# A change to a kernel

A Trainium2 kernel in raw Bass. Each change is traced through the code before it is run; then its result is given, and at the end why.

## The inputs

From the reference program:

~~~python
kernel_name = 'mk_prb_d1_jaxref_r4_9ba0bd'
~~~

The reference program's inputs, by name, type and shape:

~~~text
L0_attn_hidden_states: float32 [1, 2048, 512]
L0_attn_Wq: float32 [512, 384]
L0_attn_Wk: float32 [512, 384]
L0_attn_Wv: float32 [512, 768]
L0_attn_Wa: float32 [512, 6]
L0_attn_Wb: float32 [512, 6]
L0_attn_Wg: float32 [512, 768]
L0_attn_Wo: float32 [768, 512]
L0_attn_conv_wq: float32 [384, 4]
L0_attn_conv_wk: float32 [384, 4]
L0_attn_conv_wv: float32 [768, 4]
L0_attn_A_log: float32 [6]
L0_attn_dt_bias: float32 [6]
L0_attn_norm_weight: float32 [128]
L0_ffn_gate_cp: float32 [8134]
L0_ffn_up_cp: float32 [8134]
L0_ffn_down_cp: float32 [8134]
~~~

## The kernel

This version passes the check below. Parts that the changes do not touch are left out, as marked.

~~~python
import concourse.bass as bass
from concourse import mybir
from contextlib import ExitStack
import numpy as np
F32 = mybir.dt.float32
F16 = mybir.dt.float16
BF16 = mybir.dt.bfloat16
U8 = mybir.dt.uint8
ALU = mybir.AluOpType
ACT = mybir.ActivationFunctionType
T_ALL, D = 2048, 512
HB = D // 128
ST = 512
# ... lines 14 to 17 left out
NPAIR = NH // 2
# ... lines 19 to 26 left out
IB = INTER // 128
SUB = 32
NSUB = CH // SUB
NINST = NSUB * NCH * NH
W_SCALE = 64.0
# ... lines 32 to 34 left out
MID = 64
NW = 8
# ... lines 37 to 61 left out
def group_shapes(knot, start, powers, step):
# ... lines 63 to 66 left out
    for g in range(IB):
        for b in range(HB):
# ... lines 69 to 78 left out
            for e, j in enumerate(single):
                basis[j, b, g, b, 8 + e], sample[g, b, e] = 1.0, j
            turn[g, b] = high[0]
    basis = basis.reshape(128, HB, NP, 128).transpose(0, 2, 1, 3).reshape(128, NP * HB * 128) * W_SCALE
    hi = basis.astype(np.float16)
    tables = np.concatenate([sample.ravel(), ((sample - MID) * step).ravel(), turn.ravel()])
    return dict(basis_hi=hi, basis_lo=(basis - hi).astype(np.float16), tables=tables.astype(np.float32),
                gknot=np.ascontiguousarray(kn[member].transpose(1, 0, 2)).astype(np.float32).reshape(128, IB * HB),
# ... lines 87 to 102 left out
        self.at, self.n = at, 0
# ... lines 104 to 106 left out
def bank_uses():
# ... lines 108 to 114 left out
    order += [(i % 2, u) for i, u in enumerate(ring)] + [(2, ("sums",)), (4, ("ab",))]
# ... lines 116 to 143 left out
class Preparation:
    def __init__(self, nc, A, scr, P, sb, sem, stage, spline, split):
        self.nc, self.A, self.scr, self.P = nc, A, scr, P
# ... lines 147 to 150 left out
        def part(width):
# ... lines 152 to 154 left out
        self.ctrl = part(5 * n).rearrange("p (m k r) -> p m k r", m=3, k=5)
        self.co = part(6 * n).rearrange("p (k m a r) -> p k m a r", k=3, m=3, a=2)
        self.t1, self.t2 = (part(2 * n).rearrange("p (m a r) -> p m a r", m=3, a=2) for _ in range(2))
        self.frac = part(2 * NCR).rearrange("p (a r) -> p a r", a=2)
# ... lines 159 to 161 left out
        self.staged = [sem(f"staged{i}") for i in range(NSTG)]
        self.ab_in, self.small_in, self.hi_done, self.lo_done = sem("ab_in"), sem("small_in"), sem("hi_done"), sem("lo_done")
        self.const_made, self.padded, self.gathered = sem("const_made"), sem("padded"), sem("gathered")
        self.ctrl_in, self.sp_step, self.coef_out = sem("ctrl_in"), sem("sp_step"), sem("coef_out")
        self.nw_ready, self.nega_ready, self.coef_hi, self.coef_lo = (
            sem("nw_ready"), sem("nega_ready"), sem("coef_hi"), sem("coef_lo"))
        self.cleared = sem("cleared")
        self.pieces = [(A.Wk, 0, 0), (A.Wq, 0, KD)]
        self.pieces += [(A.Wg, 384 * i, 2 * KD + VD + 384 * i) for i in range(2)]
        self.pieces += [(A.Wv, 384 * i, 2 * KD + 384 * i) for i in range(2)]
    def parts(self, i):
        P = self.P
# ... lines 174 to 183 left out
    def load_piece(self, eng, i):
        if i >= NSTG:
            eng.wait_ge(self.lo_done, self.count(i - NSTG))
        if i < len(self.pieces):
            w, c0, _ = self.pieces[i]
            src = w.rearrange("(b p) n -> p b n", p=128)[:, :, c0:c0 + 384]
        else:
            h0 = 3 * (i - len(self.pieces))
            src = self.A.Wo.rearrange("(h p) n -> p h n", p=128)[:, h0:h0 + 3, :]
        eng.dma_start(self.parts(i)[0], src).then_inc(self.staged[i % NSTG], 16)
    def load_decay_weights(self, sp):
        sp.dma_start(self.ab_stage[:, :, 0:NH], self.A.Wa.rearrange("(b p) n -> p b n", p=128)).then_inc(self.ab_in, 16)
        sp.dma_start(self.ab_stage[:, :, NH:2 * NH], self.A.Wb.rearrange("(b p) n -> p b n", p=128)).then_inc(self.ab_in, 16)
    def load_small(self, sp):
        A, P, small_in = self.A, self.P, self.small_in
        sp.dma_start(P.dtb[:], A.dt_bias.partition_broadcast(128)).then_inc(small_in, 16)
        sp.dma_start(P.nega[:], A.A_log.partition_broadcast(128)).then_inc(small_in, 16)
        for b in range(NPAIR):
            for which, w in enumerate((A.cwk, A.cwq)):
                sp.dma_start(P.taps[:, NPAIR * which + b, :], w[128 * b:128 * b + 128, :]).then_inc(small_in, 16)
        sp.dma_start(P.taps[:, NQK:NBLK, :], A.cwv.rearrange("(b p) t -> p b t", p=128)).then_inc(small_in, 16)
        sp.dma_start(self.nw[:], A.nw.rearrange("(p a) -> p a", a=1)).then_inc(small_in, 16)
        sp.dma_start(self.frac[:, 0, :], A.frac).then_inc(small_in, 16)
    SMALL = 16 * (2 + 2 * NPAIR + 3)
    def pad_control_points(self, sp):
        A, scr, padded = self.A, self.scr, self.padded
        for m, cp in enumerate((A.gate_cp, A.up_cp, A.down_cp)):
# ... lines 211 to 215 left out
    def gather_control_points(self, sp):
        scr, runs = self.scr, self.A.runs
        sp.wait_ge(self.padded, 12 * 16)
        for c0, c1, j0 in runs:
            src = bass.AP(tensor=scr.pad.tensor, offset=scr.pad.offset + j0,
                          ap=[[NCP + 3, 3], [1, 5], [1, c1 - c0]])
            sp.dma_start(scr.ctrl[:, :, c0:c1], src, allow_slow_non_contiguous=c1 - c0 == 1).then_inc(self.gathered, 16)
# ... lines 223 to 225 left out
    def store_coefficients(self, sp):
        sp.wait_ge(self.coef_lo, 1)
        sp.dma_start(self.scr.rows.rearrange("(q i) n -> q (i n)", q=128), self.rows).then_inc(self.coef_out, 16)
        for a in range(2):
            for part in range(2):
                sp.dma_start(self.scr.coef[part, :, a, :].rearrange("k (q r) -> q k r", r=NCR),
                             self.dsp[:, part, 4 * a:4 * a + 4, :]).then_inc(self.coef_out, 16)
    COEF_OUT = 16 * (1 + 4)
    def decay_weights_high(self, act):
        act.wait_ge(self.ab_in, 32)
        self.nc.scalar.activation(self.P.wab_hi[:], self.ab_stage[:], ACT.Copy, scale=W_SCALE).then_inc(self.hi_done, 1)
    def piece_high(self, act, i):
        act.wait_ge(self.staged[i % NSTG], 16 * (i // NSTG + 1))
        src, hi, _ = self.parts(i)
        if i == len(self.pieces):
            act.wait_ge(self.small_in, self.SMALL)
            self.nc.scalar.activation(self.nw_s[:], self.nw[:], ACT.Copy, scale=W_SCALE).then_inc(self.nw_ready, 1)
            act.wait_ge(self.nw_ready, 1)
        scale = W_SCALE if i < len(self.pieces) else self.nw_s[:]
        self.nc.scalar.activation(hi, src, ACT.Copy, scale=scale).then_inc(self.hi_done, 1)
    def decay_rates(self, act):
        P = self.P
# ... lines 248 to 250 left out
        self.nc.scalar.activation(P.nega[:], P.nega[:], ACT.Copy, scale=-1.0).then_inc(self.nega_ready, 1)
    def decay_weights_low(self, dve):
        dve.wait_ge(self.hi_done, 3)
        self.nc.vector.scalar_tensor_tensor(out=self.P.wab_lo[:], in0=self.ab_stage[:], scalar=W_SCALE, in1=self.P.wab_hi[:],
                                            op0=ALU.mult, op1=ALU.subtract).then_inc(self.lo_done, 1)
    def piece_low(self, dve, i):
        dve.wait_ge(self.hi_done, self.count(i))
        src, hi, lo = self.parts(i)
        scale = W_SCALE if i < len(self.pieces) else self.nw_s[:]
        self.nc.vector.scalar_tensor_tensor(out=lo, in0=src, scalar=scale, in1=hi,
                                            op0=ALU.mult, op1=ALU.subtract).then_inc(self.lo_done, 1)
    def spline_coefficients(self, dve):
# ... lines 263 to 276 left out
        link(nc.vector.tensor_tensor(t1, p1, p2, ALU.subtract))
        link(nc.vector.tensor_tensor(t2, p3, p0, ALU.subtract))
        link(nc.vector.tensor_scalar(t2, t2, 0.5, None, ALU.mult))
        link(stt(out=c3, in0=t1, scalar=1.5, in1=t2, op0=ALU.mult, op1=ALU.add))
        link(nc.vector.tensor_tensor(t2, p2, p0, ALU.subtract))
# ... lines 282 to 297 left out
        nc.vector.tensor_scalar(hi, exact, W_SCALE, None, ALU.mult).then_inc(self.coef_hi, 1)
        dve.wait_ge(self.coef_hi, 1)
        stt(out=lo, in0=exact, scalar=W_SCALE, in1=hi, op0=ALU.mult, op1=ALU.subtract).then_inc(self.coef_lo, 1)
# ... lines 301 to 328 left out
def attend(nc, A, scr, P, nst=NST):
    uses, per = bank_uses()
    with ExitStack() as ctx:
        def sb(name, shape, dt=F32):
            return ctx.enter_context(nc.sbuf_tensor(name, shape, dt))
        def sem(name):
            return ctx.enter_context(nc.semaphore(name))
# ... lines 336 to 380 left out
        full = [sem(f"full{i}") for i in range(8)]
        done = [sem(f"done{i}") for i in range(8)]
        x_in, ln_step, ln_stats, ln_rstd, xn_ready = sem("x_in"), sem("ln_step"), sem("ln_stats"), sem("ln_rstd"), sem("xn_ready")
        xhi_ready, spilled = sem("xhi_ready"), sem("spilled")
        ab_ready, ab_exp, ab_ln, g_ready = sem("ab_ready"), sem("ab_exp"), sem("ab_ln"), sem("g_ready")
        dve_step, t32_step = sem("dve_step"), sem("t32_step")
        halo_used, raw_ready, cv_ready, silu_done, sq_ready = (
            sem("halo_used"), sem("raw_ready"), sem("cv_ready"), sem("silu_done"), sem("sq_ready"))
        dec_ready, nk_ready, ks_ready = sem("dec_ready"), sem("nk_ready"), sem("ks_ready")
        gm_ready, a_masked = sem("gm_ready"), sem("a_masked")
        taps_ready, tap_step, v_conv = sem("taps_ready"), sem("tap_step"), sem("v_conv")
        b_out, b_in, t_out, tt_out, tbd_in, w_in = (sem(n) for n in ("b_out", "b_in", "t_out", "tt_out", "tbd_in", "w_in"))
        ss_ready, t6_ready, rn_ready, og_ready, oghi_ready = (
            sem("ss_ready"), sem("t6_ready"), sem("rn_ready"), sem("og_ready"), sem("oghi_ready"))
        xr_in = [sem(f"xr_in{i}") for i in range(2)]
        y_out = [sem(f"y_out{i}") for i in range(2)]
        prep = Preparation(nc, A, scr, P, sb, sem,
# ... lines 398 to 400 left out
        late_full, late_done = sem("late_full"), sem("late_done")
# ... lines 402 to 405 left out
        x_v = A.x.rearrange("(s t p) d -> s p t d", t=NCH, p=128)
        y_v = scr.y.rearrange("(s t p) d -> s t p d", t=NCH, p=128)
        xr_v = A.x.rearrange("(s t p) d -> s t p d", t=NCH, p=128)
# ... lines 409 to 419 left out
        def _(pe):
# ... lines 421 to 425 left out
            def split_product(out, w_hi, w_lo, x_hi_, x_lo_, swap, first=True, last=True):
                todo = ((w_hi, x_hi_), (w_hi, x_lo_), (w_lo, x_hi_))
                for i, (w, xx) in enumerate(todo):
# ... lines 429 to 470 left out
            def token_sums(s):
# ... lines 472 to 474 left out
                for i, mask in enumerate((P.upto, P.after, P.ones)):
# ... lines 476 to 485 left out
            def chunk_scores(s, c):
# ... lines 487 to 492 left out
                for p, heads in enumerate(KQ_HEADS):
                    ps, f = claim(("KQ", c, p), s)
                    for k, h in enumerate(heads):
# ... lines 496 to 672 left out
        def _(dve):
# ... lines 674 to 680 left out
            def ln_moments(s):
# ... lines 682 to 686 left out
                link_ln(v.tensor_tensor(ln_d[:], stats[:, :, 1], stats[:, :, 4], ALU.subtract), 2)
# ... lines 688 to 693 left out
            def ln_apply(s):
                dve.wait_ge(ln_rstd, s.val(1, 1))
                for t in range(NCH):
                    v.tensor_scalar(xb[:, t, :], xb[:, t, :], mv[:, t, 0:1], rstd[:, t:t + 1],
                                    ALU.subtract, ALU.mult).then_inc(xn_ready, 1)
            def xn_parts(s, tiles):
                for t in tiles:
# ... lines 701 to 703 left out
                    v.tensor_tensor(x_lo[:, :, cols], ps[:].rearrange("p (b c) -> p b c", b=HB), x_hi[:, :, cols],
                                    ALU.subtract).then_inc(d, 1)
# ... lines 706 to 709 left out
            def decays(s):
# ... lines 711 to 714 left out
                link(v.scalar_tensor_tensor(out=z[:], in0=ab[:, :, 0:NH], scalar=1.0 / W_SCALE,
                                            in1=P.dtb[:].unsqueeze(1).broadcast_to([128, NCH, NH]), op0=ALU.mult, op1=ALU.add))
                link(v.tensor_scalar(nb[:], ab[:, :, NH:2 * NH], -1.0 / W_SCALE, None, ALU.mult))
# ... lines 718 to 725 left out
            def convolve(s, blocks):
                for i in range(TAPS):
                    for n in blocks:
# ... lines 729 to 732 left out
                        src = raw[:, n % 3, i:i + ST]
                        out = cv[:, n % 2, :]
                        w = P.taps[:, n, i:i + 1]
                        if i == 0:
                            ins = v.tensor_scalar(out, src, w, None, ALU.mult)
                        else:
                            dve.wait_ge(dve_step, last[n])
                            ins = v.scalar_tensor_tensor(out=out, in0=src, scalar=w, in1=out, op0=ALU.mult, op1=ALU.add)
# ... lines 741 to 757 left out
            def query_scales(s):
# ... lines 759 to 761 left out
                v.tensor_scalar(eq[:], ps[:, 0:NCHH], DK * EPS / W_SCALE ** 2, None, ALU.mult).then_inc(d, 1)
# ... lines 763 to 767 left out
            def scores(s, c):
                for hf in range(2):
                    ready(dve, ("D", c, hf), s)
                for p, heads in enumerate(KQ_HEADS):
# ... lines 772 to 774 left out
                    for k, h in enumerate(heads):
# ... lines 776 to 781 left out
            def invert_blocks(s):
# ... lines 783 to 793 left out
                half = SUB // 2
                done_to = [ones, ones]
                for j in range(SUB - 1):
                    n = SUB - 1 - j
                    todo = []
                    for k in range(2):
                        c0, c1 = half * k, min(half * (k + 1), j + 1)
                        if c0 < c1:
                            prod = tmp[:, half * half * k:half * half * k + n * (c1 - c0)]
# ... lines 803 to 808 left out
                    for k, c0, c1, prod in todo:
                        dve.wait_ge(t32_step, done_to[k])
                        rest = tv[:, j + 1:SUB, c0:c1]
                        done_to[k] = step(v.tensor_tensor(rest, rest, prod, ALU.subtract))
# ... lines 813 to 819 left out
            def solve(s):
                dve.wait_ge(v_conv, s.val(NV, NV - 1))
                for k in range(NCH + 3):
# ... lines 823 to 829 left out
                    if 0 <= c < NCH:
                        filled(dve, ("Y", c), s)
                        ps, d = out_of(("Y", c))
                        v.tensor_tensor(T1[:, c % 2, :, :], Tbd[0:64, NH * c:NH * c + NH, 0:64], heads64(ps, 0),
                                        ALU.subtract).then_inc(d, 1)
                        for hf in range(2):
# ... lines 836 to 838 left out
                            v.tensor_tensor(ws, ws, heads3(ps), ALU.subtract).then_inc(d, 1)
                    c = k - 3
                    if 0 <= c < NCH:
# ... lines 842 to 846 left out
                        v.tensor_tensor(w, w, heads64(ps, 0), ALU.subtract).then_inc(d, 1)
# ... lines 848 to 873 left out
            def mean_squares(s, c):
                dve.wait_ge(ss_ready, s.val(NCH, c + 1))
                v.scalar_tensor_tensor(out=t6[:, c % 2, :], in0=ss[:, c % 2, :], scalar=1.0 / (DV * W_SCALE ** 2),
# ... lines 877 to 884 left out
            def og_part(s, c):
                for hf in range(2):
# ... lines 887 to 889 left out
                    v.tensor_tensor(og_lo[:, hs, :], heads3(ps), og_hi[:, hs, :], ALU.subtract).then_inc(d, 1)
            def residual(s, c):
# ... lines 892 to 898 left out
                v.scalar_tensor_tensor(out=xr[:, c % 2, :], in0=ps[:], scalar=W_SCALE ** -2, in1=xr[:, c % 2, :],
# ... lines 900 to 982 left out
        def _(act):
            sc = nc.scalar
            def xn_high(s, tiles):
                if not s.first() and tiles[0] == 0:
                    act.wait_ge(spilled, s.val(32, 0))
                for t in tiles:
                    filled(act, ("ln", t), s)
                    ps, _ = out_of(("ln", t))
                    sc.activation(x_hi[:, :, CH * t:CH * t + CH], ps[:].rearrange("p (b c) -> p b c", b=HB),
                                  ACT.Copy).then_inc(xhi_ready, 1)
            def decays(s):
                act.wait_ge(ab_ready, s.val(1, 1))
                sc.activation(e1[:], az[:], ACT.Exp, scale=-1.0).then_inc(ab_exp, 1)
                sc.activation(eb[:], nb[:], ACT.Exp).then_inc(ab_exp, 1)
                act.wait_ge(ab_exp, s.val(2, 1))
                sc.activation(ln1[:], e1[:], ACT.Ln, bias=P.ones[:, 0:1]).then_inc(ab_ln, 1)
            def gates(s, c, h):
# ... lines 1000 to 1004 left out
                sc.activation(gate[:, c, 384 * h:384 * h + 384], ps[:, 0:384], ACT.Silu, scale=1.0 / W_SCALE).then_inc(d, 1)
            def raw_out(s, n):
# ... lines 1007 to 1015 left out
                sc.activation(raw[:, n % 3, TAPS - 1:], ps[:], ACT.Copy, scale=1.0 / W_SCALE).then_inc(d, 1)
            def v_taps(s, n):
# ... lines 1018 to 1027 left out
                for t in range(TAPS):
                    dst = cv[:, n % 2, :] if t == 0 else tap_products[i % 2][:, t - 1, :]
                    ins = sc.activation(dst, raw[:, n % 3, t:t + ST], ACT.Copy, scale=P.taps[:, n, t:t + 1])
                ins.then_inc(taps_ready, 1)
            def v_tokens(s, n):
# ... lines 1033 to 1037 left out
                for c in range(NCH):
                    ins = sc.activation(V[:, c, n, :], ps[:, 128 * c:128 * c + 128], ACT.Copy, scale=nk[:, ch(c, n):ch(c, n) + 1])
                ins.then_inc(d, 1)
            def silu(s, n):
# ... lines 1042 to 1049 left out
                sc.activation(dst, cv[:, n % 2, :], ACT.Silu).then_inc(silu_done, 1)
            def decay_exps(s):
                ready(act, ("sums",), s)
                tot = sums[:, 2 * NCHH:3 * NCHH].rearrange("p (c b r) -> p c b r", c=NCH, r=2)
                sc.activation(gam[:], sums[:, 0:NCHH], ACT.Exp).then_inc(dec_ready, 1)
                sc.activation(suf[:], sums[:, NCHH:2 * NCHH], ACT.Exp).then_inc(dec_ready, 1)
                for r in range(2):
                    rows = slice(DK * r, DK * r + DK)
                    sc.activation(gC[rows, :, :], tot[rows, :, :, r], ACT.Exp).then_inc(dec_ready, 1)
            def pair_exps(s, c):
                if c:
                    ready(act, ("KQ", c - 1, len(KQ_HEADS) - 1), s)
                for hf in range(2):
# ... lines 1063 to 1065 left out
                    sc.activation(E[:, hf:NH:2, :], ps[:, 0:HALF].rearrange("p (h c) -> p h c", h=3), ACT.Exp).then_inc(d, 1)
            def local(s):
# ... lines 1068 to 1097 left out
                for c in range(NCH):
# ... lines 1099 to 1102 left out
                    sc.activation(X2s[:, c % 2, :, :], ps[:, 0:64 * NH].rearrange("p (h c) -> p h c", h=NH), ACT.Copy).then_inc(d, 1)
            def q_state(s, c):
                for hf in range(2):
# ... lines 1106 to 1108 left out
                    for h in range(hf, NH, 2):
                        ins = sc.activation(O[:, c % 2, h, :], ps[:, 128 * (h // 2):128 * (h // 2) + 128], ACT.Copy,
                                            scale=gam[:, ch(c, h):ch(c, h) + 1])
                    ins.then_inc(d, 1)
            def updates(s, c):
                for hf in range(2):
# ... lines 1115 to 1117 left out
                    sc.activation(U[:, hf:NH:2, :], ps[:, 0:HALF].rearrange("p (h d) -> p h d", h=3), ACT.Copy).then_inc(d, 1)
            def squares(s, c):
                if c:
                    act.wait_ge(ss_ready, s.val(NCH, c))
                for h in range(NH):
                    if h < 2:
                        ready(act, ("AU", c, h), s)
                    ins = sc.activation(junk[:, h, :], O[:, c % 2, h, :], ACT.Square, accum_out=ss[:, c % 2, h:h + 1])
                ins.then_inc(ss_ready, 1)
            def og_high(s, c):
                for hf in range(2):
# ... lines 1129 to 1131 left out
                    sc.activation(og_hi[:, hf:NH:2, :], ps[:, 0:HALF].rearrange("p (h c) -> p h c", h=3),
                                  ACT.Copy).then_inc(oghi_ready, 1)
# ... lines 1134 to 1169 left out
        def _(pool):
            g_ = nc.gpsimd
            def ln_scale(s):
                pool.wait_ge(ln_stats, s.val(1, 1))
                g_.tensor_tensor(out=rstd[:], in0=mv[:, :, 1], in1=P.mhalf[:, 0:NCH], op=ALU.pow).then_inc(ln_rstd, 1)
# ... lines 1175 to 1179 left out
            def norm_scale(s, c):
                pool.wait_ge(t6_ready, s.val(NCH, c + 1))
                g_.tensor_tensor(out=rn[:, c % 2, :], in0=t6[:, c % 2, :], in1=P.mhalf[:, 0:NH], op=ALU.pow).then_inc(rn_ready, 1)
            def halo(s, n):
                ready(pool, ("blk", n), s)
                g_.tensor_tensor(out=raw[:, n % 3, 0:TAPS - 1], in0=P.halo[:, n, :], in1=P.zeros[:], op=ALU.add).then_inc(halo_used, 1)
                pool.wait_ge(halo_used, s.val(NBLK, n + 1))
                g_.tensor_tensor(out=P.halo[:, n, :], in0=raw[:, n % 3, ST:ST + TAPS - 1], in1=P.zeros[:], op=ALU.add).then_inc(raw_ready, 1)
            def add_taps(s, n):
# ... lines 1189 to 1191 left out
                g_.tensor_tensor(out=c, in0=c, in1=tp[:, 0, :], op=ALU.add).then_inc(tap_step, 1)
                g_.tensor_tensor(out=tp[:, 1, :], in0=tp[:, 1, :], in1=tp[:, 2, :], op=ALU.add).then_inc(tap_step, 1)
                pool.wait_ge(tap_step, s.val(2 * NV, 2 * i + 2))
                g_.tensor_tensor(out=c, in0=c, in1=tp[:, 1, :], op=ALU.add).then_inc(v_conv, 1)
            def square(s, n):
                pool.wait_ge(silu_done, s.val(NBLK, n + 1))
                src = kq[:, n % NPAIR, n // NPAIR, :]
                g_.tensor_tensor(out=square_of(n), in0=src, in1=src, op=ALU.mult).then_inc(sq_ready, 1)
            def masked_g(s, c):
                if c:
                    filled(pool, ("D", c - 1, 1), s)
                g_.tensor_tensor(out=gm[:], in0=P.upto[:].unsqueeze(1).broadcast_to([128, NH, CH]),
                                 in1=g[:, c, :].unsqueeze(2).broadcast_to([128, NH, CH]), op=ALU.mult).then_inc(gm_ready, 1)
            def mask_weights(s, c):
                ready(pool, ("KQ", c, len(KQ_HEADS) - 1), s)
                a = BA[:, 1, NH * c:NH * c + NH, :]
                g_.tensor_tensor(out=a, in0=a, in1=P.upto[:].unsqueeze(1).broadcast_to([128, NH, CH]),
                                 op=ALU.mult).then_inc(a_masked, 1)
            def local(s):
# ... lines 1211 to 1219 left out
                g_.tensor_tensor(out=nk[:], in0=sums[:, 3 * NCHH:4 * NCHH], in1=P.phalf[:, 0:NCHH],
# ... lines 1221 to 1239 left out
            g_.memset(Tbd[:], 0.0)
            g_.memset(W[:], 0.0).then_inc(prep.cleared, 1)
            with pool.Fori(0, nst - 1) as r:
# ... lines 1243 to 1249 left out
                g_.memset(W[:], 0.0)
# ... lines 1251 to 1326 left out
def feed(nc, A, scr, nst=NST):
    with ExitStack() as ctx:
        def sb(name, shape, dt=F32):
            return ctx.enter_context(nc.sbuf_tensor(name, shape, dt))
        def sem(name):
            return ctx.enter_context(nc.semaphore(name))
        GC = NCOL // IB
        NG = IB * HB
        b_hi = sb("b_hi", [128, NP, HB, 128], F16)
        b_lo = sb("b_lo", [128, NP, HB, 128], F16)
        c_hi = sb("c_hi", [128, 2, IB, 128], F16)
        c_lo = sb("c_lo", [128, 2, IB, 128], F16)
# ... lines 1339 to 1343 left out
        it = sb("it", [128, 2, IB, ST], F16)
# ... lines 1345 to 1347 left out
        def part(width):
            nonlocal used
            used += width
            return room[:, used - width:used]
        cg = part(IB * ROW)
        cf = part(2 * NG * NF).rearrange("p (m c f) -> p m c f", m=2, f=NF)
        early = part(2 * NG * NW).rearrange("p (m c e) -> p m c e", m=2, e=NW)
        tables = part(NG * (2 * NW + 1))
        gknot = part(NG)
        past = part(NG * NW // 4).bitcast(U8).rearrange("p (c e) -> p c e", e=NW)
        before = part(NG * NW // 4).bitcast(U8).rearrange("p (c e) -> p c e", e=NW)
        cubic = cg.rearrange("p (c m a k) -> p c m a k", m=3, a=2, k=4)
        sample, offset = (tables[:, NG * NW * i:NG * NW * (i + 1)].rearrange("p (c e) -> p c e", e=NW) for i in range(2))
        turn = tables[:, 2 * NG * NW:]
        sg = sb("sg", [128, 2, ST])
        hh = sb("hh", [128, 2, ST])
        yr = sb("yr", [128, 2, D])
        wt = sb("wt", [128, 2, GC])
        later_in = sb("later_in", [128, NCOL // 4], mybir.dt.uint32)
        later = later_in[:].bitcast(U8).rearrange("p (i c) -> p i c", c=GC)
        member = sb("member", [128, IB], mybir.dt.uint32)
        ident = sb("fident", [128, 128])
        pow_in = sb("pow_in", [12, 128])
        coef = dw[0:12].rearrange("p i a d -> p (i a d)").rearrange("p (a i c) -> p a i c", a=2, c=GC)
        powers = sb("powers", [12, 128], F16)
        pg = [ctx.enter_context(nc.psum_tensor(f"pg{i}", [128, 512], F32)) for i in range(2)]
        pu = [ctx.enter_context(nc.psum_tensor(f"pu{i}", [128, 512], F32)) for i in range(2)]
        pf = [ctx.enter_context(nc.psum_tensor(f"pf{i}", [128, 512], F32)) for i in range(2)]
        pd = [ctx.enter_context(nc.psum_tensor(f"pd{i}", [128, 512], F32)) for i in range(2)]
        const_in, member_in, tables_in = sem("const_in"), sem("member_in"), sem("tables_in")
        basis_in = [sem(f"basis_in{k}") for k in range(4)]
        x_in, y_in, y_out = sem("fx_in"), [sem(f"y_in{i}") for i in range(2)], [sem(f"out{i}") for i in range(2)]
        coef_in = [sem(f"coef_in{k}") for k in range(4)]
        poly_made, first_copied, picked, w_hi_made, w_made = (
            sem("poly_made"), sem("first_copied"), sem("picked"), sem("w_hi_made"), sem("w_made"))
# ... lines 1383 to 1389 stand in the diff
        down_made, down_read = sem("down_made"), sem("down_read")
        powers_ready = sem("powers_ready")
        block = ctx.enter_context(nc.Block())
        y_v = scr.y.rearrange("(s t p) d -> s t p d", t=NCH, p=128)
        o_v = A.out.rearrange("(n p) d -> n p d", p=128)
        HORNER = 6
        EARLY_STEPS = 2 * (1 + HORNER) + HORNER
# ... lines 1397 to 1407 stand in the diff
        def by_block(t):
            return t.rearrange("p (o b) -> p b o", b=IB)
        def at_samples(out, m, a, ops, k, link):
            c = [cubic[:, :, m, a, n:n + 1].broadcast_to([128, NG, NW]) for n in range(4)]
            link(ops.tensor_tensor(out, c[3] if k == 0 else out, offset, ALU.mult))
            link(ops.tensor_tensor(out, out, c[2 - k], ALU.add))
        @block.sync
        def _(sp):
            def load_coef(k):
                cols, blocks = slice(NCOL // 4 * k, NCOL // 4 * (k + 1)), slice(IB // 4 * k, IB // 4 * (k + 1))
                for row, part in ((0, 0), (4, 0), (8, 1)):
                    sp.dma_start(coef[row:row + 4, :, blocks, :].rearrange("k a i c -> k a (i c)"),
                                 scr.coef[part, :, :, cols]).then_inc(coef_in[k], 16)
                words = slice(NCOL // 16 * k, NCOL // 16 * (k + 1))
                sp.dma_start(later_in[:, words], A.later[:, words]).then_inc(coef_in[k], 16)
            def load_x(s):
                if not s.first():
                    sp.wait_ge(feat_made, s.val(NP, 0))
                sp.dma_start(x_hi[:].rearrange("p b c -> p (b c)"), scr.xh[s.idx()]).then_inc(x_in, 16)
                sp.dma_start(x_lo[:].rearrange("p b c -> p (b c)"), scr.xl[s.idx()]).then_inc(x_in, 16)
            def store(s):
                for t in range(NCH):
                    sp.wait_ge(down_read, s.val(NCH, t + 1))
                    sp.dma_start(o_v[s.val(NCH, t)], yr[:, t % 2, :]).then_inc(y_out[t % 2], 16)
            load_coef(0)
            load_x(At(None, 0))
            for k in range(1, 4):
                load_coef(k)
            load_x(At(None, 1))
            sp.wait_ge(w_made, IB)
            for k in range(4):
                bs = slice(IB // 4 * k, IB // 4 * (k + 1))
                sp.dma_start(scr.down.rearrange("(b p) n -> p b n", p=128)[:, bs, :],
                             dn[:, bs].rearrange("p b a n -> p b (a n)")).then_inc(down_stored, 16)
            load_x(At(None, 2))
            store(At(None, 0))
            with sp.Fori(0, nst - 3) as r:
                load_x(At(r, 3))
                store(At(r, 1))
            store(At(None, nst - 2))
            store(At(None, nst - 1))
            for i in range(2):
                sp.wait_ge(y_out[i], 16 * NCH // 2 * nst)
        @block.gpsimd
        def _(pool):
            g_ = nc.gpsimd
            def load_y(s, t):
                if not (s.first() and t < 2):
                    pool.wait_ge(y_out[t % 2], s.val(16 * NCH // 2, 16 * (t // 2)))
                pool.dma_start(yr[:, t % 2, :], y_v[s.idx(), t]).then_inc(y_in[t % 2], 16)
            def gather(out, g, src, arrived):
                pool.indirect_dma_start(out, None, src, bass.IndirectOffsetOnAxis(ap=member[:, g:g + 1], axis=0)
                                        ).then_inc(arrived, 16)
            pool.wait_ge(member_in, 16)
            for g in range(IB):
                gather(cg[:, ROW * g:ROW * (g + 1)], g, scr.rows, cubics_in)
            g_.memset(ident[:], 0.0).then_inc(ident_made, 1)
            pool.wait_ge(ident_made, 1)
            g_.affine_select(out=ident[:], in_=ident[:], compare_op=ALU.not_equal, fill=1.0, base=0,
                             pattern=[[-1, 128]], channel_multiplier=1).then_inc(ident_made, 1)
            pool.wait_ge(tables_in, 32)
            pool.wait_ge(cubics_in, 16 * IB)
            step = 0
            def link(ins):
                nonlocal step
                step += 1
                ins.then_inc(early_step, 1)
                pool.wait_ge(early_step, step)
            for m in range(2):
                link(g_.tensor_copy(cf[:, m, :, 0:4], cubic[:, :, m, 0, :]))
                for k in range(3):
                    at_samples(early[:, m], m, 0, g_, k, link)
# ... lines 1480 to 1485 stand in the diff
            for t in range(NCH):
                load_y(At(None, 0), t)
            with pool.Fori(0, nst - 2) as r:
                for t in range(NCH):
                    load_y(At(r, 1), t)
            for t in range(NCH):
                load_y(At(None, nst - 1), t)
        @block.tensor
        def _(pe):
            def polynomial(q):
                if q % 4 == 0:
                    pe.wait_ge(coef_in[q // 4], 64)
                if q >= 2:
                    pe.wait_ge(picked, q - 1)
                for a, ps in enumerate((pg, pu)):
                    ins = nc.tensor.matmul(ps[q % 2][:], powers[:], coef[:, a, q, :], start=True, stop=True)
                ins.then_inc(poly_made, 1)
            def features(s, k):
                if not (s.first() and k < 2):
                    pe.wait_ge(feat_ready, s.val(NP, k - 1))
                if s.first() and k % 2 == 0:
                    pe.wait_ge(basis_in[k // 2], 32)
                ps = pf[k % 2]
                for hb in range(HB):
                    f_h, f_l = b_hi[:, k, hb, :], b_lo[:, k, hb, :]
                    nc.tensor.matmul(ps[:], f_h, x_hi[:, hb, :], start=hb == 0, stop=False)
                    nc.tensor.matmul(ps[:], f_h, x_lo[:, hb, :], start=False, stop=False)
                    ins = nc.tensor.matmul(ps[:], f_l, x_hi[:, hb, :], start=False, stop=hb == HB - 1)
# ... lines 1514 to 1520 stand in the diff
                    ins = nc.tensor.transpose(pd[n % 2][:, 128 * k:128 * k + 128],
                                              flat[:, 128 * (k0 + k):128 * (k0 + k + 1)], ident[:])
                ins.then_inc(turned_made, 1)
            def gate_up(s, i, m):
                ps, made, read = ((pg[i % 2], gate_made, sg_ready), (pu[i % 2], up_made, h_ready))[m]
# ... lines 1526 to 1533 stand in the diff
                nc.tensor.matmul(ps[:], c_lo[:, m, i, :], f[:, i, :], start=False, stop=True).then_inc(made, 1)
            def down(s, t):
                if not (s.first() and t < 2):
                    pe.wait_ge(down_read, s.val(NCH, t - 1))
                ps, tok = pd[t % 2], slice(CH * t, CH * t + CH)
                for i in range(IB):
                    if t == 0 and i in (0, IB - 2, IB - 1):
                        pe.wait_ge(it_ready, s.val(IB, max(i + 1, IB - 2)))
                    nc.tensor.matmul(ps[:], it_hi[:, i, tok], dw[:, i, 0, :], start=i == 0, stop=False)
                    nc.tensor.matmul(ps[:], it_hi[:, i, tok], dw[:, i, 1, :], start=False, stop=False)
                    ins = nc.tensor.matmul(ps[:], it_lo[:, i, tok], dw[:, i, 0, :], start=False, stop=i == IB - 1)
                ins.then_inc(down_made, 1)
            def groups(s, following):
                if following is not None:
                    pe.wait_ge(x_in, following.val(32, 32))
                for k in range(NP):
                    for i in (2 * k, 2 * k + 1):
                        gate_up(s, i, 0)
                        gate_up(s, i, 1)
                    if following is not None:
                        features(following, k)
            s0 = At(None, 0)
            pe.wait_ge(powers_ready, 1)
            for q in range(4):
                polynomial(q)
            pe.wait_ge(x_in, 32)
            for k in range(NP):
                features(s0, k)
                for q in (2 * k + 4, 2 * k + 5):
                    if q < IB:
                        polynomial(q)
            pe.wait_ge(ident_made, 2)
            pe.wait_ge(early_step, EARLY_STEPS)
            pe.wait_ge(single_step, SINGLE_STEPS)
            for n in range(TURNS):
                turn_coefficients(n)
            pe.wait_ge(picked, IB)
            groups(s0, At(None, 1))
            pe.wait_ge(down_in, 16 * IB)
            for t in range(NCH):
                down(s0, t)
            with pe.Fori(0, nst - 2) as r:
                groups(At(r, 1), At(r, 2))
                for t in range(NCH):
                    down(At(r, 1), t)
            last = At(None, nst - 1)
            groups(last, None)
            for t in range(NCH):
                down(last, t)
        @block.scalar
        def _(act):
            sc = nc.scalar
            act.dma_start(member[:], A.member).then_inc(member_in, 16)
            act.dma_start(pow_in[:], A.powers).then_inc(const_in, 16)
            for k in range(4):
                cols = slice(2 * HB * 128 * k, 2 * HB * 128 * (k + 1))
                for functions, src in ((b_hi, A.basis_hi), (b_lo, A.basis_lo)):
                    act.dma_start(functions[:, 2 * k:2 * k + 2].rearrange("p k b f -> p (k b f)"), src[:, cols]
                                  ).then_inc(basis_in[k], 16)
                if k == 1:
                    act.dma_start(tables, A.tables.partition_broadcast(128)).then_inc(tables_in, 16)
                    act.dma_start(gknot, A.gknot).then_inc(tables_in, 16)
            def first_cubic(q):
                act.wait_ge(poly_made, q + 1)
                if q >= 2:
                    act.wait_ge(w_made, q - 1)
                sc.activation(wt[:, q % 2, :], pg[q % 2][:], ACT.Copy).then_inc(first_copied, 1)
            def weight_hi(q):
                act.wait_ge(picked, q + 1)
                sc.activation(down_block(0, q), by_block(wt[:, q % 2, :]), ACT.Copy).then_inc(w_hi_made, 1)
            def feature_hi(s, k):
                act.wait_ge(feat_made, s.val(NP, k + 1))
                if not s.first():
                    act.wait_ge(up_made, s.val(IB, 2 * k + 2 - IB))
                sc.activation(f[LOW, 2 * k, :], pf[k % 2][LOW, :], ACT.Copy, scale=1.0 / W_SCALE).then_inc(feat_hi, 1)
# ... lines 1609 to 1617 stand in the diff
                    act.wait_ge(h_ready, s.val(IB, i - 1))
                sc.activation(sg[:, i % 2, :], pg[i % 2][:], ACT.Silu, scale=1.0 / W_SCALE).then_inc(sg_ready, 1)
            def inter_hi(s, i):
                act.wait_ge(h_ready, s.val(IB, i + 1))
                sc.activation(it_hi[:, i, :], hh[:, i % 2, :], ACT.Copy).then_inc(hi_ready, 1)
            def groups(s, following):
                for k in range(NP):
                    for i in (2 * k, 2 * k + 1):
                        gated(s, i)
                        if i >= 1:
                            inter_hi(s, i - 1)
                    if following is not None and k >= 1:
                        feature_hi(following, k - 1)
                inter_hi(s, IB - 1)
                if following is not None:
                    feature_hi(following, NP - 1)
            def make(q):
                if q < IB:
                    first_cubic(q)
                if 1 <= q <= IB:
                    weight_hi(q - 1)
            s0 = At(None, 0)
            for k in range(NP):
                make(2 * k)
                make(2 * k + 1)
                if k >= 1:
                    feature_hi(s0, k - 1)
            make(IB)
            feature_hi(s0, NP - 1)
            for n in range(TURNS):
                turned_high(n)
            groups(s0, At(None, 1))
            with act.Fori(0, nst - 2) as r:
                groups(At(r, 1), At(r, 2))
            groups(At(None, nst - 1), None)
        @block.vector
        def _(dve):
            v = nc.vector
            def pick(q):
                dve.wait_ge(first_copied, q + 1)
                if q % 4 == 0:
                    dve.wait_ge(coef_in[q // 4], 64)
                v.copy_predicated(wt[:, q % 2, :], later[:, q, :], pu[q % 2][:]).then_inc(picked, 1)
            def weight_lo(q):
                dve.wait_ge(w_hi_made, q + 1)
                v.tensor_tensor(down_block(1, q), by_block(wt[:, q % 2, :]), down_block(0, q), ALU.subtract).then_inc(w_made, 1)
            def feature_lo(s, k):
                dve.wait_ge(feat_hi, s.val(2 * NP, 2 * k + 1))
                v.scalar_tensor_tensor(out=f[HIGH, 2 * k, :], in0=pf[k % 2][LOW, :], scalar=1.0 / W_SCALE,
                                       in1=f[LOW, 2 * k, :], op0=ALU.mult, op1=ALU.subtract).then_inc(feat_lo, 1)
                dve.wait_ge(feat_hi, s.val(2 * NP, 2 * k + 2))
                v.scalar_tensor_tensor(out=f[LOW, 2 * k + 1, :], in0=pf[k % 2][HIGH, :], scalar=1.0 / W_SCALE,
                                       in1=f[HIGH, 2 * k + 1, :], op0=ALU.mult, op1=ALU.subtract).then_inc(feat_ready, 1)
            step = 0
            def link(ins):
                nonlocal step
                step += 1
                ins.then_inc(single_step, 1)
                dve.wait_ge(single_step, step)
            def sample_masks():
                dve.wait_ge(tables_in, 32)
                wide = gknot.unsqueeze(2).broadcast_to([128, NG, NW])
                link(v.tensor_tensor(before, wide, sample, ALU.is_gt))
                link(v.tensor_tensor(past, wide, turn.unsqueeze(2).broadcast_to([128, NG, NW]), ALU.is_gt))
            def next_cubic(m):
                link(v.tensor_copy(cf[:, m, :, 4:8], cubic[:, :, m, 1, :]))
                link(v.copy_predicated(cf[:, m, :, 4:8], past[:, :, 0:4], cubic[:, :, m, 0, :]))
            def first_samples(m):
# ... lines 1686 to 1697 stand in the diff
                if not (s.first() and i < 2):
                    dve.wait_ge(it_ready, s.val(IB, i - 1))
                v.tensor_tensor(hh[:, i % 2, :], sg[:, i % 2, :], pu[i % 2][:], ALU.mult).then_inc(h_ready, 1)
            def inter_lo(s, i):
                dve.wait_ge(hi_ready, s.val(IB, i + 1))
                v.tensor_tensor(it_lo[:, i, :], hh[:, i % 2, :], it_hi[:, i, :], ALU.subtract).then_inc(it_ready, 1)
            def finish(s, t):
                dve.wait_ge(down_made, s.val(NCH, t + 1))
                dve.wait_ge(y_in[t % 2], s.val(16 * NCH // 2, 16 * (t // 2 + 1)))
                v.scalar_tensor_tensor(out=yr[:, t % 2, :], in0=pd[t % 2][:], scalar=W_SCALE ** -2, in1=yr[:, t % 2, :],
                                       op0=ALU.mult, op1=ALU.add).then_inc(down_read, 1)
            def groups(s, following):
                for k in range(NP):
                    for i in (2 * k, 2 * k + 1):
                        product(s, i)
                        if i >= 1:
                            inter_lo(s, i - 1)
                    if following is not None and k >= 1:
                        feature_lo(following, k - 1)
                inter_lo(s, IB - 1)
                if following is not None:
                    feature_lo(following, NP - 1)
            def finish_all(s):
                for t in range(NCH):
                    finish(s, t)
            def make(q):
                if q < IB:
                    pick(q)
                if 1 <= q <= IB:
                    weight_lo(q - 1)
            s0 = At(None, 0)
            dve.wait_ge(const_in, 16)
            v.tensor_copy(powers[:], pow_in[:]).then_inc(powers_ready, 1)
            for k in range(NP):
                make(2 * k)
# ... lines 1733 to 1748 left out
            for n in range(TURNS):
# ... lines 1750 to 1757 left out
class Arrays:
    def __init__(self, aps, out, runs):
# ... lines 1760 to 1766 left out
        self.basis_hi, self.basis_lo, self.tables, self.gknot, self.member = (
            aps[n] for n in ("basis_hi", "basis_lo", "tables", "gknot", "member"))
# ... lines 1769 to 1784 left out
        self.ident, self.ones, self.after, self.upto, self.level32 = (
            sb(n, [128, 128]) for n in ("ident", "ones", "after", "upto", "level32"))
        self.pair = sb("pair", [128, 2])
        self.mhalf, self.phalf = sb("mhalf", [128, NCH * NH]), sb("phalf", [128, NCH * NH])
        self.S, self.halo, self.zeros = (
            sb("S", [128, NPAIR, DV]), sb("halo", [128, NBLK, TAPS - 1]), sb("zeros", [128, TAPS - 1]))
def build(nc, A, nst=NST):
# ... lines 1792 to 1794 left out
    with ExitStack() as ctx:
        def sb(name, shape, dt=F32):
            return ctx.enter_context(nc.sbuf_tensor(name, shape, dt))
        P = Persistent(sb)
        attend(nc, A, scr, P, nst)
    feed(nc, A, scr, nst)
# ... lines 1801 to 1817 left out
~~~

## The check

Each version is built for the chip and then run in the instruction-level simulator with its race detector on. The run must end, and the outputs must be finite and agree with the reference within bounds. A version can fail by a data race, a semaphore race, a deadlock, NaN or inf, wrong values, a read of memory that it has not written, or a refusal by the build. The simulator fills memory that was never written with NaN and refuses most reads of bytes that still belong to an earlier tile.

## Change 1, to the kernel above

~~~diff
--- before.py
+++ after.py
@@ -1383,7 +1383,7 @@
         down_stored, down_in = sem("down_stored"), sem("down_in")
         cubics_in, early_step, single_step, turned_made, ident_made = (
             sem("cubics_in"), sem("early_step"), sem("single_step"), sem("turned_made"), sem("ident_made"))
-        turned_hi, turned_lo = sem("turned_hi"), sem("turned_lo")
+        turned_hi, turned_lo, hi_copied, lo_copied = sem("turned_hi"), sem("turned_lo"), sem("hi_copied"), sem("lo_copied")
         feat_made, feat_hi, feat_lo, feat_ready = sem("feat_made"), sem("feat_hi"), sem("feat_lo"), sem("feat_ready")
         gate_made, up_made, sg_ready, h_ready, hi_ready, it_ready = (
             sem("gate_made"), sem("up_made"), sem("sg_ready"), sem("h_ready"), sem("hi_ready"), sem("it_ready"))
@@ -1397,11 +1397,11 @@
         SINGLE_STEPS = 2 + 2 * 3 + HORNER
         TURNS = 2 * NP // 4
         LOW, HIGH = slice(0, 64), slice(64, 128)
-        COPIES = [(e, half) for e, own in enumerate((LOW, HIGH)) for half in (own, HIGH if e == 0 else LOW)]
+        HALVES = ((LOW, HIGH), (HIGH, LOW))
         def turned(part, n, e, half):
-            m, k0 = n % 2, 4 * (n // 2)
-            return (part[half, m, 2 * k0 + e:2 * k0 + 8:2, :],
-                    pd[n % 2][(LOW, HIGH)[e], :].rearrange("p (k r) -> p k r", r=128))
+            return part[half, n % 2, 8 * (n // 2) + e:8 * (n // 2) + 8:2, :]
+        def turned_from(n, e):
+            return pd[n % 2][HALVES[e][0], :].rearrange("p (k r) -> p k r", r=128)
         PN = GC // IB
         def down_block(part, i):
             return dn[:, :, part, PN * i:PN * i + PN]
@@ -1480,6 +1480,10 @@
             for k in range(3):
                 at_samples(cf[:, 1, :, 8:NF], 1, 1, g_, k, link)
             assert step == EARLY_STEPS
+            for n in range(TURNS):
+                for e, (own, other) in enumerate(HALVES):
+                    pool.wait_ge(turned_lo, 2 * n + e + 1)
+                    g_.tensor_copy(turned(c_lo, n, e, other), turned(c_lo, n, e, own)).then_inc(lo_copied, 1)
             pool.wait_ge(down_stored, 4 * 16)
             for g in range(IB):
                 gather(dw[:, g].rearrange("p a n -> p (a n)"), g, scr.down, down_in)
@@ -1514,7 +1518,7 @@
                 ins.then_inc(feat_made, 1)
             def turn_coefficients(n):
                 if n >= 2:
-                    pe.wait_ge(turned_lo, 4 * (n - 1))
+                    pe.wait_ge(turned_lo, 2 * (n - 1))
                 m, k0 = n % 2, 4 * (n // 2)
                 flat = cf[:, m].rearrange("p c f -> p (c f)")
                 for k in range(4):
@@ -1526,8 +1530,8 @@
                 if not (s.first() and i < 2):
                     pe.wait_ge(read, s.val(IB, i - 1))
                 if s.first() and i % 8 == 0 and m == 0:
-                    pe.wait_ge(turned_hi, 8 * (i // 8 + 1))
-                    pe.wait_ge(turned_lo, 8 * (i // 8 + 1))
+                    pe.wait_ge(hi_copied, 4 * (i // 8 + 1))
+                    pe.wait_ge(lo_copied, 4 * (i // 8 + 1))
                 if m == 0 and i % 2 == 0:
                     pe.wait_ge(feat_ready, s.val(NP, i // 2 + 1))
                 nc.tensor.matmul(ps[:], c_hi[:, m, i, :], f[:, i, :], start=True, stop=False)
@@ -1609,9 +1613,11 @@
                 sc.activation(f[HIGH, 2 * k + 1, :], pf[k % 2][HIGH, :], ACT.Copy, scale=1.0 / W_SCALE).then_inc(feat_hi, 1)
             def turned_high(n):
                 act.wait_ge(turned_made, n + 1)
-                for e, half in COPIES:
-                    out, src = turned(c_hi, n, e, half)
-                    sc.activation(out, src, ACT.Copy, scale=W_SCALE).then_inc(turned_hi, 1)
+                for e, (own, other) in enumerate(HALVES):
+                    sc.activation(turned(c_hi, n, e, own), turned_from(n, e), ACT.Copy, scale=W_SCALE).then_inc(turned_hi, 1)
+                for e, (own, other) in enumerate(HALVES):
+                    act.wait_ge(turned_hi, 2 * n + e + 1)
+                    sc.activation(turned(c_hi, n, e, other), turned(c_hi, n, e, own), ACT.Copy).then_inc(hi_copied, 1)
             def gated(s, i):
                 act.wait_ge(gate_made, s.val(IB, i + 1))
                 if not (s.first() and i < 2):
@@ -1686,12 +1692,10 @@
                 dve.wait_ge(early_step, (1 + HORNER, EARLY_STEPS)[m])
                 link(v.copy_predicated(cf[:, m, :, 8:NF], before, early[:, m]))
             def turned_low(n):
-                for e, half in COPIES:
-                    own = COPIES[2 * e][1]
-                    out, src = turned(c_lo, n, e, half)
-                    dve.wait_ge(turned_hi, 4 * n + 2 * e + 2)
-                    v.scalar_tensor_tensor(out=out, in0=src, scalar=W_SCALE, in1=turned(c_hi, n, e, own)[0],
-                                           op0=ALU.mult, op1=ALU.subtract).then_inc(turned_lo, 1)
+                for e, (own, other) in enumerate(HALVES):
+                    dve.wait_ge(turned_hi, 2 * n + e + 1)
+                    v.scalar_tensor_tensor(out=turned(c_lo, n, e, own), in0=turned_from(n, e), scalar=W_SCALE,
+                                           in1=turned(c_hi, n, e, own), op0=ALU.mult, op1=ALU.subtract).then_inc(turned_lo, 1)
             def product(s, i):
                 dve.wait_ge(sg_ready, s.val(IB, i + 1))
                 dve.wait_ge(up_made, s.val(IB, i + 1))
~~~

### Trace

1. The hunks, in order.
   - Semaphores: `hi_copied` and `lo_copied` are added.
   - Helpers: `COPIES` becomes `HALVES`. `turned` returns one SBUF slice, and `turned_from` returns the PSUM source in `pd[n % 2]`.
   - Pool: after the early steps, 2·TURNS `tensor_copy` instructions on `c_lo`, own half to other half.
   - PE `turn_coefficients`: the wait becomes `turned_lo` ≥ 2(n-1).
   - PE `gate_up`: the waits move to `hi_copied` and `lo_copied`, 4(i//8+1) each.
   - ACT `turned_high`: two activations from PSUM, then two SBUF copies within `c_hi`.
   - DVE `turned_low`: two instructions per n instead of four.

2. Slices and shapes. The old index was `2 * k0 + e:2 * k0 + 8:2` with k0 = 4(n//2), and the new one is `8 * (n // 2) + e:8 * (n // 2) + 8:2`. For n=0, e=0 both give 0,2,4,6; for n=2, e=1 both give 9,11,13,15. The output is [64,4,128] and `turned_from` is [64,4,128] from one bank. `HALVES[e][0]` is LOW for e=0 and HIGH for e=1, the same rows as `(LOW, HIGH)[e]`. Every use of `COPIES` that is printed is replaced, and each `turned` call now takes a single AP.

3. Counts. `groups` runs i over 2k and 2k+1 for k < NP, and basis loads use four groups of two k, so NP=8 and IB=16. TURNS = 16//4 = 4. Totals are turned_hi 8, turned_lo 8, hi_copied 8 and lo_copied 8. `gate_up` waits for 4 at i=0 and 8 at i=8. Turns n=0 and n=1 (m=0 and m=1, k0=0) fill i=0..7 and give four increments, while n=2 and n=3 fill 8..15. The thresholds match the blocks consumed, for both m.

4. Is a stale `4 * n` threshold left on turned_hi or turned_lo? DVE waits turned_hi ≥ 2n+e+1: 1, 2 for n=0; 5, 6 for n=2; 7, 8 for n=3. ACT supplies exactly 2 per n, so the last wait is met. Pool waits turned_lo for 1 to 8, and DVE supplies 8. PE waits 2 at n=2 and 4 at n=3. No printed wait exceeds its supply.

5. Does PE overwrite `pd[0]` at n=2 while something still reads it? PE waits turned_lo ≥ 2. DVE instruction 2 reads `pd[0]` HIGH and started after turned_hi ≥ 2, so both ACT reads of `pd[0]` are finished. The SBUF copies that replaced the other two reads do not touch PSUM. At n=3, turned_lo ≥ 4 covers `pd[1]` in the same way.

6. Do ACT and DVE collide in one bank? While DVE reads `pd[n%2]` LOW after turned_hi ≥ 2n+1, ACT may read HIGH of that bank. LOW is partitions 0–63 and HIGH is 64–127, so no quadrant is shared; the Trainium skill's PSUM page reports that accesses to different quadrants of a bank run clean. When DVE reads HIGH, turned_hi ≥ 2n+2 has closed both ACT reads, and ACT's next PSUM work is the other bank.

7. `down(s0, 0)` and `down(s0, 1)` write `pd` without a down_read wait. What orders them now after the turned reads? At i=8 PE waited lo_copied ≥ 8. Pool's eighth copy had waited `turned_lo` ≥ 8, hence all DVE reads of `pd`, and each of those stood behind ACT's turned_hi. The indirect chain replaces the direct waits completely.

8. ACT's own-to-other copy is a same-engine read after write. For e=0 `act.wait_ge(turned_hi, 2 * n + e + 1)` waits for the first own write, and for e=1 for the second. Only ACT increments turned_hi, its queue is strict FIFO and the increments are attached to the activations, so value 2n+1 means the n, e=0 write. At n=3 the values are 7 and 8. The read is closed.

9. Overlap inside `c_hi`: ACT's e=0 copy writes HIGH at even i. At that time DVE may read LOW even i or HIGH odd i. The e=1 copy writes LOW odd i, against the DVE reads of LOW even i or HIGH odd i. The byte ranges interleave in runs of 128 fp16 but do not meet. Shared reads of the own half are harmless.

10. `c_lo` has two writers. DVE writes LOW even and HIGH odd, while Pool writes HIGH even and LOW odd. Pool reads the own part only after the matching turned_lo. DVE may be writing the next e or n, which is another index or m. No Pool copy reads a region written by an earlier Pool copy, so the warning about unsynchronised Q7 cores has no producer here.

11. PE reads all 128 partitions of `c_hi[:, m, i, :]` and `c_lo[:, m, i, :]`. The other halves are covered by hi_copied and lo_copied. The own halves precede them, since each copy waited for its own source. Could lo_copied reach 4 out of order? Each core takes the Pool instructions in order and an instruction completes only when all eight have answered, so the fourth completion implies the first three.

12. Operand legality. Pool's new `tensor_copy` is SBUF to SBUF in F16, 64 partitions, starts 0 and 64; no PSUM operand reaches Pool. The skill does not say whether Pool may shift partitions by 64. The starts are quadrant-aligned, and no printed line forbids the shift; this remains a small doubt. ACT's copies make the same shift, with one input. The DVE instruction has only one PSUM input, and its `c_hi` operand shares the output's partitions.

13. Deadlock? Pool now stops on turned_lo before `down_stored`, the `dw` gathers and `load_y`. DVE's `turned_low` needs turned_hi, then ACT needs turned_made, then PE needs ident_made 2, early_step and single_step, plus polynomials and features. Pool supplied the first two earlier in its stream, and ACT, DVE and SP supply the rest. `down_in` is waited on by PE only after `groups(s0, ...)`, and `y_in` by DVE only in `finish`. PE's gate waits on lo_copied, which depends on nothing in the gather. The printed part contains no cycle; lines 1733 to 1748 on DVE are left out.

14. Values: the other half used to be the same fp16 rounding of the same source, and a Copy of an fp16 value through fp32 is exact. `c_lo`'s other half was computed from identical operands, so it too is the same number. The omitted `scale` on ACT's second copy is right, because W_SCALE is already applied.

15. Weighing: no fault was found. The riskiest new access is Pool's write of the other half of `c_lo` ahead of the gate matmuls, closed by `pe.wait_ge(lo_copied, 4 * (i // 8 + 1))`. The residual risk is a builder rule against the Pool partition shift. The version is expected to pass.

Verdict before the run: it passes the check (chance of passing: 91 in 100).

### Result

The version failed with a data race.

~~~text
RaceCondition: Serialization hazard (Pool instruction with Q7 core 0 reading SBUF partitions 64-79 then Pool instruction with Q7 core 4 reading SBUF partitions 64-79): the earlier instruction is Pool instruction #328 and engine Pool is only synchronized with Pool instructions through #320 when the current instruction issues; two Q7 cores both reading, or both writing, the same 16 SBUF partitions at the same time can corrupt data and hang the Pool engine (seen on trn2 hardware). Make the Pool engine wait for the earlier instruction's completion before it issues the current one.
Earlier instruction:
I-5597 :  PL TensorCopy wait:S[turned_lo]>=8 out=[dt.float16@c_lo_set+3200:[[4096, 64], [256, 4], [1, 128]]] in=[dt.float16@c_lo_set+265344:[[4096, 64], [256, 4], [1, 128]]]  update:S[lo_copied]++1
Current instruction:
I-5601 :  PL DMACopy out=[dt.float16@dw_set:[[16384, 128], [1, 1024]]] in=[dt.float16@down_rows_set:[[1024, 2048], [1, 1024]], dt.uint32@member_set:[[16, 128], [1, 1]], R[Pool_last_index_5599]] queue=qPoolDynamic mode=Copy oob_is_err=True cce_op=AluOpType.bypass single_packet=False ant_dge_precooked=False  update:S[down_in]+=16
~~~

## Trying a fix

The message pairs Pool instruction #328, the eighth `g_.tensor_copy` (n=3, e=1), with the first gather into `dw`. That copy reads the HIGH half of `c_lo`. Cores are counted from the operand's start partition, so core 0 reads partitions 64-79. The gather reads `member[:, g:g + 1]` from partition 0, so core 4 reads 64-79. Pool knows its own completions only through #320, before the eight copies. `pool.wait_ge(down_stored, 4 * 16)` says nothing of them, and the last copy's wait on `turned_lo` orders only its start. Change 1 set this off by placing the copies before the gathers. The repair must make Pool wait for all 2 * TURNS = 8 completions of `lo_copied`. Among the copies both halves always fall to cores 0-3 in the same order, so one wait after the loop is enough.

~~~diff
--- before.py
+++ after.py
@@ -1485,4 +1485,5 @@
                     pool.wait_ge(turned_lo, 2 * n + e + 1)
                     g_.tensor_copy(turned(c_lo, n, e, other), turned(c_lo, n, e, own)).then_inc(lo_copied, 1)
+            pool.wait_ge(lo_copied, 2 * TURNS)
             pool.wait_ge(down_stored, 4 * 16)
             for g in range(IB):
~~~

The eighth increment of `lo_copied` comes with the last copy's completion, so no core is still in a copy when a gather issues. The count is 2 * 4 = 8, all supplied by earlier Pool instructions, so no new cycle arises. The wait takes no space and changes no value. The remaining risk is a fault after the first gather, in the gate matmuls or later, which the stop hid; the coverage by `hi_copied` and `lo_copied` makes that unlikely. Chance of passing: 93 in 100.

The patched version passed the check.

The run confirms that one wait on `lo_copied` closes the overlap, and no second fault showed; the patched version was not run on a chip. The patch cures the fault and keeps every part of the change. It gives up only the overlap of the last Pool copies with the issue of the first `dw` gather. The same wait directly after `pool.wait_ge(down_stored, 4 * 16)` would also precede every gather.

## Why change 1 failed

The rule that decides the case: two Q7 cores must not both read, or both write, the same 16 SBUF partitions at once, and each operand's cores are counted from its own start partition. The rule comes from the message, and the hazard is real on trn2. The Trainium skill's GPSIMD page agrees that consecutive Pool instructions are no barrier between cores. A chip can be harmed; no chip run is shown.

Before the change, `link` waited on `early_step` after each of the last Pool compute instructions, so nothing was open at the gathers.

The trace in hindsight. Step 10 went wrong. It dismissed the Q7 danger because "No Pool copy reads a region written by an earlier Pool copy". That assumed only stale reads matter and only between copies; two reads by different cores were not considered.

Step 13 reached the exact place, "Pool now stops on turned_lo before `down_stored`, the `dw` gathers", but tested it for deadlock only. Step 12 noted "starts 0 and 64" and asked whether the shift is legal, not which core handles each start. Step 15 was therefore wrong to find no fault and to leave a builder rule as the residual risk: its PE wait on `lo_copied` protects the matmuls, not Pool's own next instruction.

The printed code showed the risk: a 64-partition operand starting at 64, then `member[:, g:g + 1]` over 128 partitions, with no Pool wait on `lo_copied`. The old `link` waited after every Pool instruction it wrapped, while the new copies only increment.

The counts in steps 3 to 5 hold.

To carry over. When Pool compute instructions are added and their operands start at other partitions than those of Pool instructions before or after them, map each operand to its Q7 cores from its own start. Check that Pool waits for the earlier instruction's completion before a later one, an indirect DMA included, reads or writes the same partitions with other cores.
